# A change to a kernel

A Trainium2 kernel in Tile for eight cores. Each change is traced through the code before it is run; then its result is given, and at the end why.

## The inputs

From the reference program:

~~~python
kernel_name = 'mk_adj_resnorm_d1_adj_512_f7b6cd'
_drawn_inputs = setup_float32
def setup_float32(seed: int = 0):
    np.random.seed(seed)
    _w = jnp.asarray
    def _rec_inputs():
        import jax
        import jax.numpy as jnp
        _gk = jax.random.key(0)
        x = 7.34e-05 + 1 * jax.random.normal(jax.random.fold_in(_gk, 1), (16, 1024, 512), jnp.float32)
        _a = jax.random.bernoulli(jax.random.fold_in(_gk, 2), 0.03125, (1024, 1024))
        _a = jnp.logical_or(_a, jnp.swapaxes(_a, -1, -2))
        _a = jnp.logical_or(_a, jnp.eye(1024, dtype=bool))
        _af = _a.astype(jnp.float32)
        adj = _af
        return x, adj
    x, adj = _rec_inputs()
    def _L0_gnn_setup():
        import jax, jax.numpy as jnp
        import numpy as np
        B, N, D, H = (16, 1025, 512, 8)
        LN_EPS = 1e-05
        def _make_mask(key, n):
            n_proto = n - 1
            adj = jax.random.bernoulli(key, 0.03, (n_proto, n_proto)).astype(jnp.float32)
            adj = jnp.clip(adj + adj.T + jnp.eye(n_proto, dtype=jnp.float32), 0.0, 1.0)
            mask = jnp.zeros((n, n), dtype=jnp.float32)
            mask = mask.at[0, :].set(1.0).at[:, 0].set(1.0)
            mask = mask.at[1:, 1:].set(adj)
            return mask
        key = jax.random.key(0)
        ks = jax.random.split(key, 7)
        s = 1.0 / np.sqrt(D)
        return {'x': jax.random.normal(ks[0], (B, N, D), dtype=jnp.float32), 'w_qkv': jax.random.uniform(ks[1], (D, 3 * D), dtype=jnp.float32, minval=-s, maxval=s), 'w_proj': jax.random.uniform(ks[2], (D, D), dtype=jnp.float32, minval=-s, maxval=s), 'b_proj': jnp.zeros((D,), dtype=jnp.float32), 'ln_gamma': jnp.ones((D,), dtype=jnp.float32), 'ln_beta': jnp.zeros((D,), dtype=jnp.float32), 'attn_mask': _make_mask(ks[3], N)}
    _L0_gnn_all = _L0_gnn_setup()
    _L0_gnn_in = {k: v for k, v in _L0_gnn_all.items() if k in ('w_qkv', 'w_proj', 'b_proj', 'ln_gamma', 'ln_beta', )}
    del _L0_gnn_all
    return {
        "x": x,
        "adj": adj,
        "L0_gnn_w_qkv": _L0_gnn_in["w_qkv"],
        "L0_gnn_w_proj": _L0_gnn_in["w_proj"],
        "L0_gnn_b_proj": _L0_gnn_in["b_proj"],
        "L0_gnn_ln_gamma": _L0_gnn_in["ln_gamma"],
        "L0_gnn_ln_beta": _L0_gnn_in["ln_beta"],
    }
def setup_float32(seed=0):
    import zlib
    import numpy as np
    out = dict(_drawn_inputs(seed))
    spreads = {'L0_gnn_b_proj': (0.0, 0.1), 'L0_gnn_ln_gamma': (1.0, 0.2), 'L0_gnn_ln_beta': (0.0, 0.1)}
    factors = {}
    for name, (base, spread) in spreads.items():
        noise = np.random.default_rng([zlib.crc32(name.encode()), seed]).standard_normal(out[name].shape)
        drawn = base * np.exp(spread * noise) if base else spread * noise
        out[name] = jnp.asarray(drawn.astype(out[name].dtype))
    for name, factor in factors.items():
        out[name] = (out[name] * factor).astype(out[name].dtype)
    return out
def setup_inputs():
    return {k: jnp.asarray(v).astype(jnp.bfloat16) for k, v in setup_float32(0).items()}
~~~

## The kernel

This version passes the check below.

~~~python
import concourse.bass as bass
import concourse.tile as tile
from concourse import mybir
from concourse.libnrt import ArmIdentity
from concourse.kernels.custom_comms.mesh import tile_mesh_allgather_device
from concourse.kernels.custom_comms.operand import get_peer_info
BF = mybir.dt.bfloat16
F32 = mybir.dt.float32
ALU = mybir.AluOpType
ACTF = mybir.ActivationFunctionType
D = 512
N = 1024
H = 8
HD = 64
NT = 8
KT = 4
EPS = 1e-5
SAFE = 70.0
SLACK = 1.08
def input_shard_spec():
    return {"x": (("core_a", "core_b", "hbm"), None, None), "adj": (("core_a", "core_b", "hbm"), None)}
def kernel(tc, ins, outs):
    nc = tc.nc
    x, adj = ins["x"], ins["adj"]
    wqkv, wproj = ins["L0_gnn_w_qkv"], ins["L0_gnn_w_proj"]
    bproj, gam, bet = ins["L0_gnn_b_proj"], ins["L0_gnn_ln_gamma"], ins["L0_gnn_ln_beta"]
    out = outs[0]
    import contextlib
    with contextlib.ExitStack() as st:
        const = st.enter_context(tc.tile_pool(name="const", bufs=1))
        ptp = st.enter_context(tc.tile_pool(name="ptp", bufs=3))
        work = st.enter_context(tc.tile_pool(name="work", bufs=2))
        small = st.enter_context(tc.tile_pool(name="small", bufs=8))
        ps_s = st.enter_context(tc.tile_pool(name="ps_s", bufs=3, space=bass.MemoryType.PSUM))
        ps_av = st.enter_context(tc.tile_pool(name="ps_av", bufs=1, space=bass.MemoryType.PSUM))
        ps_m = st.enter_context(tc.tile_pool(name="ps_m", bufs=1, space=bass.MemoryType.PSUM))
        CHUNKS = [(0, 0, 4), (0, 4, 4), (1, 0, 4), (1, 4, 2), (1, 6, 1), (1, 7, 1)]
        PIECES = [(0, 0, 4), (1, 0, 4), (2, 0, 4), (3, 0, 2), (4, 0, 1), (5, 0, 1)]
        early = [False]
        def mtile(shape, dtype, name):
            if early[0]:
                return ps_s.tile(shape, dtype, name=name, tag="S")
            return ps_m.tile(shape, dtype, name=name, tag="m")
        recv = [nc.dram_tensor(f"recv{q}", [8, 128, n, D], BF, kind="Internal") for q, (_, _, n) in enumerate(PIECES)]
        xs = const.tile([128, 2, NT, D], BF, name="xs")
        wq = const.tile([128, KT, 3 * D], BF, name="wq")
        wp = const.tile([128, KT, D], BF, name="wp")
        adjb = const.tile([128, N], BF, name="adjb")
        adjbT = const.tile([128, NT * 128], BF, name="adjbT")
        adjT = const.tile([128, 8, NT * 128], BF, name="adjT")
        ident = const.tile([128, 128], BF, name="ident")
        gb = const.tile([128, D], BF, name="gb")
        bb = const.tile([128, D], BF, name="bb")
        be = const.tile([128, D], BF, name="be")
        xr = x[:, :, :].rearrange("b (t p) d -> b p t d", p=128)
        wr = wqkv[:, :].rearrange("(k p) c -> p k c", p=128)
        warm = const.tile([128, 512], BF, name="warm")
        nc.vector.memset(warm[:], 0.0)
        nc.sync.dma_start(out=xs[:, 0, 0:2, :], in_=xr[0, :, 0:2, :])
        nc.scalar.dma_start(out=wq[:, :, 0:2 * D], in_=wr[:, :, 0:2 * D])
        nc.sync.dma_start(out=xs[:, 0, 2:4, :], in_=xr[0, :, 2:4, :])
        nc.sync.dma_start(out=xs[:, 0, 4:8, :], in_=xr[0, :, 4:8, :])
        nc.sync.dma_start(out=adjb[:], in_=adj[:, :])
        nc.sync.dma_start(out=wq[:, :, 2 * D:], in_=wr[:, :, 2 * D:])
        def late_loads():
            nc.scalar.dma_start(out=xs[:, 1, 0:4, :], in_=xr[1, :, 0:4, :])
            nc.scalar.dma_start(out=xs[:, 1, 4:8, :], in_=xr[1, :, 4:8, :])
            nc.scalar.dma_start(out=wp[:], in_=wproj[:, :].rearrange("(k p) c -> p k c", p=128))
            nc.scalar.dma_start(out=gb[:], in_=gam[:].partition_broadcast(128))
            nc.scalar.dma_start(out=bb[:], in_=bproj[:].partition_broadcast(128))
            nc.scalar.dma_start(out=be[:], in_=bet[:].partition_broadcast(128))
        nc.gpsimd.memset(ident[:], 0.0)
        nc.gpsimd.affine_select(
            out=ident[:], in_=ident[:], pattern=[[-1, 128]], compare_op=ALU.not_equal,
            fill=1.0, base=0, channel_multiplier=1,
        )
        xT = [None, None]
        QT = [[None] * 4, [None] * 4]
        KTt = [[None] * 4, [None] * 4]
        V = [const.tile([128, NT, H, HD + 1], BF, name=f"V{b}") for b in range(2)]
        for b in range(2):
            nc.gpsimd.memset(V[b][:, :, :, HD:HD + 1], 1.0)
        mhalf = const.tile([128, 1], F32, name="mhalf")
        nc.gpsimd.memset(mhalf[:], -0.5)
        wpc, bbc = wp, bb
        csum = const.tile([128, KT + 1], F32, name="csum")
        cmean = const.tile([128, KT + 1], F32, name="cmean")
        def center_proj(k):
            src = wp[:, k, :] if k < KT else bb[:]
            nc.vector.tensor_reduce(out=csum[:, k:k + 1], in_=src, axis=mybir.AxisListType.X, op=ALU.add)
            nc.vector.tensor_scalar(out=cmean[:, k:k + 1], in0=csum[:, k:k + 1], scalar1=-1.0 / D, scalar2=None, op0=ALU.mult)
            nc.vector.tensor_scalar(out=src, in0=src, scalar1=cmean[:, k:k + 1], scalar2=None, op0=ALU.add)
        def xpose_x(b, t):
            if t == 0:
                xT[b] = const.tile([128, KT, N], BF, name="xT", tag="xT", bufs=2)
            ps = mtile([128, KT, 128], BF, "pxT")
            for k in range(KT):
                nc.tensor.transpose(ps[:, k, :], xs[:, b, t, k * 128:(k + 1) * 128], ident[:])
            nc.vector.tensor_copy(xT[b][:, :, t * 128:(t + 1) * 128], ps[:])
        def xpose_adj():
            ps = mtile([128, NT, 128], BF, "paT")
            for jt in range(NT):
                nc.tensor.transpose(ps[:, jt, :], adjb[:, jt * 128:(jt + 1) * 128], ident[:])
            nc.vector.tensor_scalar(out=adjbT[:], in0=ps[:].rearrange("p a b -> p (a b)"), scalar1=0.0, scalar2=None,
                                    op0=ALU.not_equal)
        ss = const.tile([128, 2, NT], F32, name="ss")
        bound = const.tile([128, 2], F32, name="bound")
        damp = const.tile([128, 2], F32, name="damp")
        quart = const.tile([1, 1], F32, name="quart")
        lam = const.tile([1, 1], F32, name="lam")
        onesr = const.tile([1, 128], BF, name="onesr")
        nc.gpsimd.memset(quart[:], 0.25)
        nc.gpsimd.memset(onesr[:], 1.0)
        GS = {}
        def x_norm_v(b, t):
            sq = work.tile([128, D], BF, name="sqx", tag="sq")
            nc.vector.scalar_tensor_tensor(out=sq[:], in0=xs[:, b, t, :], scalar=1.0, in1=xs[:, b, t, :],
                                           op0=ALU.mult, op1=ALU.mult, accum_out=ss[:, b, t:t + 1])
        def x_norm(b, t):
            sq = work.tile([128, D], BF, name="sqx", tag="sq")
            nc.scalar.activation(sq[:], xs[:, b, t, :], ACTF.Square, accum_out=ss[:, b, t:t + 1])
        def gram():
            Gt = [ps_s.tile([128, H, 64], F32, name=f"pG{w}", tag="S") for w in range(2)]
            for w in range(2):
                for h in range(H):
                    c0 = w * D + h * 64
                    for k in range(KT):
                        nc.tensor.matmul(Gt[w][0:64, h, :], wq[:, k, c0:c0 + 64], wq[:, k, c0:c0 + 64],
                                         start=(k == 0), stop=(k == KT - 1))
            GS["g"] = [const.tile([64, H, 64], BF, name=f"Gs{w}") for w in range(2)]
            nc.vector.tensor_copy(GS["g"][0][:], Gt[0][0:64])
            nc.scalar.copy(GS["g"][1][:], Gt[1][0:64])
        def gram2():
            g = GS["g"]
            At = [ps_s.tile([128, H, 64], F32, name=f"pA{w}", tag="S") for w in range(2)]
            for w in range(2):
                for h in range(H):
                    nc.tensor.matmul(At[w][0:64, h, :], g[w][:, h, :], g[1 - w][:, h, :], start=True, stop=True)
            GS["a"] = [const.tile([64, H, 64], BF, name=f"As{w}") for w in range(2)]
            nc.vector.tensor_copy(GS["a"][0][:], At[0][0:64])
            nc.scalar.copy(GS["a"][1][:], At[1][0:64])
        def gram3():
            a_ = GS["a"]
            A2 = mtile([128, H, 64], F32, "pA2")
            for h in range(H):
                nc.tensor.matmul(A2[0:64, h, :], a_[1][:, h, :], a_[0][:, h, :], start=True, stop=True)
            r = small.tile([64, H], F32, name="gr", bufs=1)
            nc.vector.tensor_reduce(out=r[:], in_=A2[0:64], axis=mybir.AxisListType.X, op=ALU.add,
                                    apply_absolute_value=True)
            r1 = small.tile([64, 1], BF, name="gr1", bufs=1)
            nc.vector.tensor_reduce(out=r1[:], in_=r[:], axis=mybir.AxisListType.X, op=ALU.max)
            GS["r"] = r1
        def gram4():
            l4 = mtile([1, 64], F32, "pl4")
            nc.tensor.matmul(l4[:], GS["r"][:], ident[0:64, 0:64], start=True, stop=True)
            l1 = small.tile([1, 1], F32, name="gl1", bufs=1)
            nc.vector.tensor_reduce(out=l1[:], in_=l4[:], axis=mybir.AxisListType.X, op=ALU.max)
            nc.gpsimd.tensor_tensor(out=lam[:], in0=l1[:], in1=quart[:], op=ALU.pow)
        def shift1(b):
            m = small.tile([128, 1], BF, name="xm", bufs=1)
            nc.vector.tensor_reduce(out=m[:], in_=ss[:, b, :], axis=mybir.AxisListType.X, op=ALU.max)
            px = mtile([1, 128], F32, "pxm")
            nc.tensor.matmul(px[:], m[:], ident[:], start=True, stop=True)
            x2 = small.tile([1, 1], F32, name="x2", bufs=1)
            nc.vector.tensor_reduce(out=x2[:], in_=px[:], axis=mybir.AxisListType.X, op=ALU.max)
            GS["x", b] = small.tile([1, 1], BF, name="xl", bufs=1)
            nc.vector.tensor_tensor(out=GS["x", b][:], in0=x2[:], in1=lam[:], op=ALU.mult)
        def shift2(b):
            pc = mtile([128, 1], F32, "pc")
            nc.tensor.matmul(pc[:], onesr[:], GS["x", b][:], start=True, stop=True)
            nc.vector.tensor_scalar(out=bound[:, b:b + 1], in0=pc[:], scalar1=0.125 * SLACK, scalar2=SAFE,
                                    op0=ALU.mult, op1=ALU.max)
            r = small.tile([128, 1], F32, name="rb", bufs=1)
            nc.vector.reciprocal(r[:], bound[:, b:b + 1])
            nc.vector.tensor_scalar(out=damp[:, b:b + 1], in0=r[:], scalar1=SAFE, scalar2=1.0, op0=ALU.mult, op1=ALU.min)
        def proj_qk(b, hp, which, half, damped=True):
            ps = mtile([128, 512], F32, "pqk")
            c0 = which * D + hp * 128
            for k in range(KT):
                nc.tensor.matmul(ps[:], wq[:, k, c0:c0 + 128], xT[b][:, k, half * 512:(half + 1) * 512],
                                 start=(k == 0), stop=(k == KT - 1))
            L = (QT if which == 0 else KTt)[b]
            if L[hp] is None:
                L[hp] = const.tile([128, N], BF, name=f"QK{which}_{hp}", tag=f"QK{which}_{hp}")
            dst = L[hp]
            if which == 0 and damped:
                nc.scalar.mul(dst[:, half * 512:(half + 1) * 512], ps[:], damp[:, b:b + 1])
            elif early[0]:
                nc.scalar.copy(dst[:, half * 512:(half + 1) * 512], ps[:])
            else:
                nc.vector.tensor_copy(dst[:, half * 512:(half + 1) * 512], ps[:])
        def proj_v(b, t):
            ps = mtile([128, 512], F32, "pv")
            for k in range(KT):
                nc.tensor.matmul(ps[:], xT[b][:, k, t * 128:(t + 1) * 128], wq[:, k, 2 * D:3 * D],
                                 start=(k == 0), stop=(k == KT - 1))
            nc.vector.tensor_copy(V[b][:, t, :, 0:HD], ps[:].rearrange("p (h d) -> p h d", h=H))
        units = [(ch, hp) for ch in range(len(CHUNKS)) for hp in range(4)]
        LASTU = len(units) - 1
        steps = []
        for u, (ch, hp) in enumerate(units):
            n = CHUNKS[ch][2]
            for g in range(n):
                steps.append((u, g, n))
        PT = {}
        AV = {}
        OS = {}
        OUTC = {}
        def geom(u):
            ch, hp = units[u]
            b, t0, n = CHUNKS[ch]
            return ch, b, hp, t0, n, 128 * n
        def s_group(u, g):
            ch, b, hp, t0, n, w = geom(u)
            if g == 0:
                PT[u] = ptp.tile([128, NT, 2, w], BF, name="PT", tag="PT")
            pt = PT[u]
            per = 512 // w
            pss = []
            for i in range(2):
                j0 = (2 * g + i) * per
                ps = ps_s.tile([128, 2, 512], F32, name="pS", tag="S")
                pv = ps[:].rearrange("p h (a q) -> p h a q", q=w)
                for a in range(per):
                    jt = j0 + a
                    for hh in range(2):
                        nc.tensor.matmul(
                            pv[:, hh, a, :], KTt[b][hp][hh * 64:(hh + 1) * 64, jt * 128:(jt + 1) * 128],
                            QT[b][hp][hh * 64:(hh + 1) * 64, t0 * 128:t0 * 128 + w], start=True, stop=True)
                pss.append((j0, pv))
            for j0, pv in pss:
                if per == 1:
                    nc.scalar.activation(pt[:, j0], pv[:, :, 0, :], ACTF.Exp, scale=0.125)
                else:
                    nc.scalar.activation(pt[:, j0:j0 + per].rearrange("p a h q -> p h a q"), pv, ACTF.Exp, scale=0.125)
        def mask_group(u, g):
            ch, b, hp, t0, n, w = geom(u)
            per = 512 // w
            for i in range(2):
                on_pool = i == 1 and (g < 3 if n == 4 else g == 0 and n == 2)
                eng = nc.gpsimd if on_pool else nc.vector
                if n == 1:
                    j0 = i * per
                    mk = adjT[:, t0, j0 * 128:(j0 + per) * 128].rearrange("p (a i) -> p a i", i=128)
                    pv = PT[u][:, j0:j0 + per]
                    eng.tensor_tensor(out=pv, in0=pv, in1=mk.unsqueeze(2).broadcast_to([128, per, 2, 128]), op=ALU.mult)
                    continue
                for a in range(per):
                    jt = (2 * g + i) * per + a
                    mk = adjT[:, t0:t0 + n, jt * 128:(jt + 1) * 128].unsqueeze(1).broadcast_to([128, 2, n, 128])
                    pv = PT[u][:, jt].rearrange("p h (r i) -> p h r i", i=128)
                    eng.tensor_tensor(out=pv, in0=pv, in1=mk, op=ALU.mult)
        def av_part(u, g):
            ch, b, hp, t0, n, w = geom(u)
            per = 512 // w
            if n == 4:
                heads, jts, first, last = (g // 2,), range(4 * (g % 2), 4 * (g % 2) + 4), g % 2 == 0, g % 2 == 1
            else:
                heads, jts, first, last = (0, 1), range(2 * g * per, 2 * (g + 1) * per), g == 0, g == n - 1
            nh = len(heads)
            if first:
                pav = ps_av.tile([128, 512], F32, name="pAV", tag="av")
                AV[u] = pav[:, 0:nh * n * (HD + 1)].rearrange("p (h i d) -> p h i d", h=nh, d=HD + 1)
            for jt in jts:
                for i, hh in enumerate(heads):
                    for it in range(n):
                        nc.tensor.matmul(
                            AV[u][:, i, it, :], PT[u][:, jt, hh, it * 128:(it + 1) * 128],
                            V[b][:, jt, hp * 2 + hh, :], start=(jt == 0 and it == 0 and i == 0), stop=(jt == NT - 1),
                            skip_group_check=True)
            if last:
                if hp == 0 and heads[0] == 0:
                    OS[ch] = work.tile([128, n, D], BF, name="Osb", tag="Osb", bufs=2)
                o = OS[ch]
                r = small.tile([128, nh, n], F32, name="rz")
                nc.vector.reciprocal(r[:], AV[u][:, :, :, HD])
                c0 = hp * 128 + heads[0] * 64
                ov = o[:, :, c0:c0 + 64 * nh].rearrange("p i (h d) -> p h i d", h=nh)
                nc.vector.tensor_tensor(out=ov, in0=AV[u][:, :, :, 0:HD],
                                        in1=r[:].unsqueeze(3).broadcast_to([128, nh, n, HD]), op=ALU.mult)
        onef = const.tile([128, 1], F32, name="onef")
        nc.gpsimd.memset(onef[:], 1.0)
        def rsqrt(o, v, n):
            ve = small.tile([128, n], F32, name="ve")
            nc.vector.tensor_scalar(out=ve[:], in0=v, scalar1=EPS, scalar2=None, op0=ALU.add)
            nc.gpsimd.tensor_tensor(out=o, in0=ve[:], in1=mhalf[:].broadcast_to([128, n]), op=ALU.pow)
        LN = {}
        def ln_T(key, tiles, evac):
            n = len(tiles)
            pT = mtile([128, n, KT, 128], BF, "pOT")
            for i, o_t in enumerate(tiles):
                for k in range(KT):
                    nc.tensor.transpose(pT[:, i, k, :], o_t[:, k * 128:(k + 1) * 128], ident[:])
            oT = work.tile([128, n, KT, 128], BF, name="oT", tag="oT")
            if evac == "act":
                nc.scalar.copy(oT[:], pT[:])
            else:
                nc.vector.tensor_copy(oT[:], pT[:])
            LN[key] = dict(oT=oT, n=n)
        def ln_proj(key, i, x_t, mode):
            L = LN[key]
            n = L["n"]
            if i == 0:
                L["oc"] = work.tile([128, n, D], BF, name="oc", tag="oc")
                L["var"] = small.tile([128, n], F32, name="var")
                L["xb"] = work.tile([128, n, D], BF, name="xb", tag="xb")
                nc.gpsimd.tensor_tensor(out=L["xb"][:], in0=x_t, in1=be[:].unsqueeze(1).broadcast_to([128, n, D]), op=ALU.add)
            oc, var = L["oc"], L["var"]
            ps = mtile([128, D], F32, "pO")
            if mode == "act":
                nc.tensor.matmul(ps[:], onesr[:], bbc[0:1, :], start=True, stop=False)
            for k in range(KT):
                nc.tensor.matmul(ps[:], L["oT"][:, i, k, :], wpc[:, k, :], start=(k == 0 and mode != "act"), stop=(k == KT - 1))
            if mode == "act":
                nc.scalar.copy(oc[:, i, :], ps[:])
            else:
                nc.vector.tensor_tensor(out=oc[:, i, :], in0=ps[:], in1=bbc[:], op=ALU.add)
            sq = work.tile([128, D], BF, name="sq", tag="sq")
            nc.scalar.activation(sq[:], oc[:, i, :], ACTF.Square, scale=float(D) ** -0.5, accum_out=var[:, i:i + 1])
        def ln1(key):
            L = LN[key]
            L["rstd"] = small.tile([128, L["n"]], F32, name="rstd")
            rsqrt(L["rstd"][:], L["var"][:], L["n"])
        def ln2(key):
            L = LN[key]
            oc, xb, n = L["oc"], L["xb"], L["n"]
            w = work.tile([128, n, D], BF, name="w", tag="w", bufs=2)
            for i in range(n):
                nc.vector.tensor_scalar(out=w[:, i, :], in0=gb[:], scalar1=L["rstd"][:, i:i + 1], scalar2=1.0,
                                        op0=ALU.mult, op1=ALU.add)
            nc.vector.tensor_tensor(out=w[:], in0=oc[:], in1=w[:], op=ALU.mult)
            nc.vector.tensor_tensor(out=xb[:], in0=w[:], in1=xb[:], op=ALU.add)
            ln_stats(L)
        def ln_stats(L):
            n = L["n"]
            stt = small.tile([128, n, 6], F32, name="stt")
            mv = small.tile([128, n, 2], F32, name="mv")
            for i in range(n):
                nc.vector.bn_stats(out=stt[:, i, :], in_=L["xb"][:, i, :])
            for i in range(n):
                nc.vector.bn_aggr(out=mv[:, i, :], in_=stt[:, i, :])
            L["mv"] = mv
            L["rs2"] = small.tile([128, n], F32, name="rs2")
            rsqrt(L["rs2"][:], mv[:, :, 1], n)
        def ln3(key, out_t):
            L = LN[key]
            for i in range(L["n"]):
                nc.vector.tensor_scalar(out=out_t[:, i, :], in0=L["xb"][:, i, :], scalar1=L["mv"][:, i, 0:1],
                                        scalar2=L["rs2"][:, i:i + 1], op0=ALU.subtract, op1=ALU.mult)
        def c_T(ch, i0, n, evac="dve"):
            ln_T((ch, i0), [OS[ch][:, i0 + i, :] for i in range(n)], evac)
        def c_proj(ch, i0, n, i, mode="dve"):
            b, t0, _ = CHUNKS[ch]
            ln_proj((ch, i0), i, xs[:, b, t0 + i0:t0 + i0 + n, :], mode)
        def c_ln(ph, ch, i0, n):
            if ph == 1:
                ln1((ch, i0))
            elif ph == 2:
                ln2((ch, i0))
            else:
                if i0 == 0:
                    OUTC[ch] = work.tile([128, CHUNKS[ch][2], D], BF, name="outc", tag="outc", bufs=2)
                ln3((ch, i0), OUTC[ch][:, i0:i0 + n, :])
        def tail(ch):
            b, t0, _ = CHUNKS[ch]
            xb = work.tile([128, 1, D], BF, name="xb", tag="xb")
            nc.gpsimd.tensor_tensor(out=xb[:, 0, :], in0=xs[:, b, t0, :], in1=be[:], op=ALU.add)
            ps = mtile([128, D], F32, "pOl")
            nc.tensor.matmul(ps[:], onesr[:], bbc[0:1, :], start=True, stop=False)
            oT = work.tile([128, KT, 128], BF, name="oTl", tag="oT")
            oTb = work.tile([128, 128], BF, name="oTb", tag="oTb", bufs=1)
            for k0, k1 in ((0, KT - 1), (KT - 1, KT)):
                pT = ps_s.tile([128, KT, 128], BF, name="pOT", tag="S")
                for k in range(k0, k1):
                    nc.tensor.transpose(pT[:, k, :], OS[ch][:, 0, k * 128:(k + 1) * 128], ident[:])
                if k0 == 0:
                    nc.scalar.copy(oT[:, 0:k1, :], pT[:, 0:k1, :])
                else:
                    nc.vector.tensor_copy(oTb[:], pT[:, k0, :])
                for k in range(k0, k1):
                    nc.tensor.matmul(ps[:], oT[:, k, :] if k0 == 0 else oTb[:], wpc[:, k, :], start=False, stop=(k == KT - 1))
            var = small.tile([128, 1], F32, name="var")
            sq = work.tile([128, D], BF, name="sq", tag="sq")
            nc.scalar.activation(sq[:], ps[:], ACTF.Square, scale=float(D) ** -0.5, accum_out=var[:])
            og = work.tile([128, D], BF, name="og", tag="oc")
            nc.vector.tensor_tensor(out=og[:], in0=ps[:], in1=gb[:], op=ALU.mult)
            xo = work.tile([128, D], BF, name="xo", tag="w", bufs=2)
            nc.vector.tensor_tensor(out=xo[:], in0=ps[:], in1=xb[:, 0, :], op=ALU.add)
            ve = small.tile([128, 1], F32, name="vel")
            nc.gpsimd.tensor_scalar(out=ve[:], in0=var[:], scalar1=EPS, scalar2=0.0, op0=ALU.add, op1=ALU.add)
            rstd = small.tile([128, 1], F32, name="rstd")
            nc.gpsimd.tensor_tensor(out=rstd[:], in0=ve[:], in1=mhalf[:], op=ALU.pow)
            nc.vector.scalar_tensor_tensor(out=xb[:, 0, :], in0=og[:], scalar=rstd[:], in1=xo[:], op0=ALU.mult, op1=ALU.add)
            L = dict(xb=xb, n=1)
            ln_stats(L)
            LN[ch, 0] = L
            c_ln(3, ch, 0, 1)
        okgath = const.tile([1, 8, 8], F32, name="okgath")
        okmine = const.tile([1, 8], F32, name="okmine")
        badi = const.tile([1, 1], mybir.dt.int32, name="badi")
        def check_rows():
            m = small.tile([1, 1], F32, name="bmax", bufs=1)
            nc.vector.tensor_reduce(out=m[:], in_=bound[0:1, :], axis=mybir.AxisListType.X, op=ALU.max)
            nc.vector.tensor_scalar(out=okmine[:], in0=m[:].broadcast_to([1, 8]), scalar1=1.0, scalar2=None, op0=ALU.mult)
        def decide():
            m = small.tile([1, 1], F32, name="mall", bufs=1)
            nc.vector.tensor_reduce(out=m[:], in_=okgath[:], axis=mybir.AxisListType.XY, op=ALU.max)
            nc.vector.tensor_scalar(out=badi[:], in0=m[:], scalar1=SAFE, scalar2=None, op0=ALU.is_gt)
        mineb = nc.dram_tensor("slow_mine", [2, N, D], BF, kind="Internal")
        everyb = nc.dram_tensor("slow_every", [8, 2, N, D], BF, kind="Internal")
        def slow_path():
            sm = ptp.tile([128, N], F32, name="sm", tag="PT")
            bias = ptp.tile([128, N], F32, name="bias", tag="PT")
            sc = ptp.tile([128, 3, N], BF, name="sc", tag="PT")
            p, msk = sc[:, 0], sc[:, 1]
            pT = sc[:, 2].rearrange("p (a b) -> p a b", a=NT)
            o = work.tile([128, D], BF, name="Oslow", tag="Osb", bufs=2)
            ot = work.tile([128, D], BF, name="outslow", tag="outc", bufs=2)
            for b in range(2):
                QT[b] = [None] * 4
                KTt[b] = [None] * 4
                for t in range(NT):
                    xpose_x(b, t)
                for hp in range(4):
                    for half in range(2):
                        proj_qk(b, hp, 0, half, False)
                        proj_qk(b, hp, 1, half)
                with tc.For_i(0, NT, 1) as r0_:
                    i0 = r0_ * 128
                    adjrow = work.tile([128, N], BF, name="adjrow", tag="adjrow", bufs=1)
                    nc.vector.tensor_copy(adjrow[:].unsqueeze(1), adjT[:, bass.ds(r0_, 1), :])
                    pm = mtile([128, NT, 128], BF, "pm")
                    for jt in range(NT):
                        nc.tensor.transpose(pm[:, jt, :], adjrow[:, jt * 128:(jt + 1) * 128], ident[:])
                    nc.vector.tensor_copy(msk, pm[:].rearrange("p a b -> p (a b)"))
                    nc.vector.tensor_scalar(out=bias[:], in0=msk, scalar1=-1.0, scalar2=1e30, op0=ALU.add, op1=ALU.mult)
                    qrow = work.tile([128, 4, 128], BF, name="qrow", tag="qrow", bufs=1)
                    for hp in range(4):
                        nc.vector.tensor_copy(qrow[:, hp, :], QT[b][hp][:, bass.ds(i0, 128)])
                    for h in range(H):
                        hp, r0 = h // 2, (h % 2) * 64
                        pS = ps_s.tile([128, 2, 512], F32, name="pSs", tag="S")
                        for half in range(2):
                            nc.tensor.matmul(pS[:, half, :], qrow[r0:r0 + 64, hp, :],
                                             KTt[b][hp][r0:r0 + 64, half * 512:(half + 1) * 512], start=True, stop=True)
                        nc.vector.tensor_tensor(out=sm[:], in0=pS[:].rearrange("p a b -> p (a b)"), in1=bias[:], op=ALU.add)
                        mx = small.tile([128, 1], F32, name="mx")
                        nc.vector.tensor_reduce(out=mx[:], in_=sm[:], axis=mybir.AxisListType.X, op=ALU.max)
                        nb = small.tile([128, 1], F32, name="nb")
                        nc.vector.tensor_scalar(out=nb[:], in0=mx[:], scalar1=-0.125, scalar2=None, op0=ALU.mult)
                        nc.scalar.activation(p, sm[:], ACTF.Exp, scale=0.125, bias=nb[:])
                        nc.vector.tensor_tensor(out=p, in0=p, in1=msk, op=ALU.mult)
                        pp = mtile([128, NT, 128], BF, "pp")
                        for jt in range(NT):
                            nc.tensor.transpose(pp[:, jt, :], sc[:, 0, jt * 128:(jt + 1) * 128], ident[:])
                        nc.vector.tensor_copy(pT, pp[:])
                        pa = ps_av.tile([128, HD + 1], F32, name="pas", tag="av")
                        for jt in range(NT):
                            nc.tensor.matmul(pa[:], sc[:, 2, jt * 128:(jt + 1) * 128], V[b][:, jt, h, :],
                                             start=(jt == 0), stop=(jt == NT - 1))
                        rr = small.tile([128, 1], F32, name="rr")
                        nc.vector.reciprocal(rr[:], pa[:, HD:HD + 1])
                        nc.vector.tensor_scalar(out=o[:, h * 64:(h + 1) * 64], in0=pa[:, 0:HD], scalar1=rr[:],
                                                scalar2=None, op0=ALU.mult)
                    xrow = work.tile([128, D], BF, name="xrow", tag="xrow", bufs=1)
                    nc.sync.dma_start(out=xrow[:], in_=x[b, bass.ds(i0, 128), :])
                    ln_T("slow", [o], "dve")
                    ln_proj("slow", 0, xrow[:].unsqueeze(1), "dve")
                    ln1("slow")
                    ln2("slow")
                    ln3("slow", ot[:].unsqueeze(1))
                    nc.sync.dma_start(out=mineb[b, bass.ds(i0, 128), :], in_=ot[:])
            tile_mesh_allgather_device(tc, everyb[:], mineb[:], replica_groups=[list(range(8))])
            nc.sync.dma_start(out=out[:, :, :].rearrange("(r b) n d -> r b n d", r=8), in_=everyb[:])
        outr = out[:, :, :].rearrange("(r b) (t p) d -> b t r p d", r=8, p=128)
        outp = out[:, :, :].rearrange("(r b) (t p) d -> b r p t d", r=8, p=128)
        NP_ = len(PIECES)
        with tc.collective(replica_groups=[list(range(8))], shared_outs=[r[:] for r in recv] + [okgath[:], adjT[:]], sems=NP_ + 2) as cc:
            def send(q):
                ch, i0, n = PIECES[q]
                b, t0, _ = CHUNKS[ch]
                t0 += i0
                for arm in tc.SwitchCoreId([mybir.EngineType.Pool, mybir.EngineType.SP], n=128):
                    rank = arm.logical % 8
                    chip = [ArmIdentity(k, n=128) for k in range(int(arm) // 8 * 8, int(arm) // 8 * 8 + 8)]
                    pas = {a.logical % 8: a.pa for a in chip}
                    src = OUTC[ch][:, i0:i0 + n, :]
                    if rank == 0:
                        inc = sum(bin(get_peer_info(pas[r], arm.pa).peer_dma_mask).count("1") for r in range(1, 8))
                        nc.sync.dma_start(out=outp[b, 0][:, t0:t0 + n, :], in_=src)
                        cc.wait_inc(cc.sems[q], inc, acquire=[recv[q][:]])
                        if n > 1:
                            for r in range(1, 8):
                                nc.sync.dma_start(out=outp[b, r][:, t0:t0 + n, :], in_=recv[q][r])
                        else:
                            nc.sync.dma_start(out=outr[b, t0, 1:8], in_=recv[q][1:8, :, 0, :])
                    else:
                        pi = get_peer_info(arm.pa, pas[0])
                        cc.remote_dma(recv[q][rank], src, remote_sem=cc.sems[q], pid=pi.peer_pid,
                                      routing_id=pi.peer_routing_id, dma_engine_mask=pi.peer_dma_mask)
            import heapq
            bg = []
            cnt = [0]
            def add(dl, cost, f, *a, est=0):
                heapq.heappush(bg, (dl, cnt[0], cost, f, a, est))
                cnt[0] += 1
            def pop(s):
                for i, t in enumerate(sorted(bg)):
                    if t[5] <= s:
                        bg.remove(t)
                        heapq.heapify(bg)
                        t[3](*t[4])
                        return t[2]
                return None
            LAG = 5
            ET = mybir.EngineType
            with tc.manual_schedule(engines={ET.PE, ET.DVE, ET.Activation, ET.Pool}):
                pw = ps_av.tile([128, 512], F32, name="pw", tag="av")
                for i in range(5):
                    nc.tensor.matmul(pw[:], warm[:, 0:128], warm[:], start=(i == 0), stop=(i == 4))
                early[0] = True
                xpose_x(0, 0)
                xpose_x(0, 1)
                x_norm(0, 0)
                x_norm(0, 1)
                pw2 = ps_av.tile([128, 512], F32, name="pw2", tag="av")
                for i in range(4):
                    nc.tensor.matmul(pw2[:], warm[:, 0:128], warm[:], start=(i == 0), stop=(i == 3))
                gram()
                xpose_x(0, 2)
                xpose_x(0, 3)
                x_norm(0, 2)
                gram2()
                x_norm_v(0, 3)
                proj_qk(0, 0, 1, 0)
                proj_qk(0, 1, 1, 0)
                xpose_x(0, 4)
                xpose_x(0, 5)
                gram3()
                x_norm(0, 4)
                x_norm_v(0, 5)
                proj_qk(0, 2, 1, 0)
                xpose_x(0, 6)
                xpose_x(0, 7)
                gram4()
                x_norm(0, 6)
                x_norm_v(0, 7)
                proj_qk(0, 3, 1, 0)
                shift1(0)
                proj_qk(0, 0, 1, 1)
                xpose_adj()
                cc.remote_dma_broadcast_einops(adjT[:], adjbT[:], remote_sem=cc.sems[NP_ + 1], repeat="R p f -> S p R f")
                cc.wait_inc(cc.sems[NP_ + 1], 16, acquire=[adjT[:]])
                shift2(0)
                proj_v(0, 0)
                proj_qk(0, 0, 0, 0)
                late_loads()
                proj_v(0, 1)
                proj_v(0, 2)
                early[0] = False
                for b in range(2):
                    for hp in range(4):
                        s0 = b * 32 + hp * 4
                        e_ = s0 - 11 if b else 0
                        if not (b == 0 and hp == 0):
                            if b:
                                add(s0 - 1, 1.05, proj_qk, b, hp, 1, 0, est=e_)
                            add(s0 - 1, 1.05, proj_qk, b, hp, 0, 0, est=e_)
                            add(s0 + 1, 1.05, proj_qk, b, hp, 1, 1, est=e_)
                        add(s0 + 15 if b == 0 else 46 + 2 * hp, 1.05, proj_qk, b, hp, 0, 1, est=e_)
                timed = {}
                def at(s, cost, f, *a):
                    timed.setdefault(s, []).append((cost, f, a))
                def gather_flag():
                    check_rows()
                    cc.remote_dma_broadcast_einops(okgath[:], okmine[:], remote_sem=cc.sems[NP_], repeat="R p f -> S p R f")
                    cc.wait_inc(cc.sems[NP_], 16, acquire=[okgath[:]])
                for t in range(8):
                    if t > 2:
                        add(LAG + t // 4 - 1, 1.05, proj_v, 0, t)
                    at(8 + t, 0.3, xpose_x, 1, t)
                    at(8 + t, 0.0, x_norm, 1, t)
                    add(18 + 2 * t, 1.05, proj_v, 1, t, est=10)
                at(18, 0.1, shift1, 1)
                at(19, 0.1, shift2, 1)
                at(22, 0.0, gather_flag)
                at(56, 0.0, decide)
                for k in range(KT + 1):
                    at(9 + 2 * k, 0.0, center_proj, k)
                nstep = len(steps)
                av_at = {}
                w_ = 0
                for s in range(nstep + LAG):
                    lag = LAG if s < 50 else (3 if s < 61 else 2)
                    n = 0
                    while w_ <= s - lag and w_ < nstep and n < 2:
                        av_at.setdefault(s, []).append(w_)
                        w_ += 1
                        n += 1
                credit = 0.0
                mk_next = 0
                for s in range(nstep + 2):
                    while bg and bg[0][0] <= s and bg[0][5] <= s:
                        credit -= pop(s)
                    if s < nstep:
                        s_group(*steps[s][:2])
                    while mk_next < nstep and mk_next <= s - (2 if s < 50 else 1):
                        mask_group(*steps[mk_next][:2])
                        mk_next += 1
                    todo = timed.pop(s, [])
                    for cost, f, a_ in todo[:1]:
                        f(*a_)
                        credit -= cost
                    if not todo and bg and credit > 0.5:
                        credit -= pop(s) or 0
                    for w_ in av_at.get(s, []):
                        u, g, n = steps[w_]
                        av_part(u, g)
                        ch, hp = units[u]
                        if g == n - 1 and hp == 3:
                            if ch < 2:
                                for i0 in (0, 2):
                                    t0 = s + 2 + 3 * i0
                                    at(t0, 0.6, c_T, ch, i0, 2)
                                    at(t0 + 2, 1.05, c_proj, ch, i0, 2, 0)
                                    at(t0 + 3, 1.05, c_proj, ch, i0, 2, 1)
                                    at(t0 + 5, 0.0, c_ln, 1, ch, i0, 2)
                                    at(t0 + 6, 0.0, c_ln, 2, ch, i0, 2)
                                    at(t0 + 8, 0.0, c_ln, 3, ch, i0, 2)
                                at(s + 18, 0.0, send, ch)
                            elif ch == 2:
                                for i0 in (0, 2):
                                    t0 = s + 1 + i0
                                    at(t0, 0.6, c_T, ch, i0, 2, "act")
                                    at(t0 + 1, 1.3, c_proj, ch, i0, 2, 0, "act")
                                    at(t0 + 2, 1.3, c_proj, ch, i0, 2, 1, "act")
                                    at(t0 + 3, 0.0, c_ln, 1, ch, i0, 2)
                                    at(t0 + 4, 0.0, c_ln, 2, ch, i0, 2)
                                    at(t0 + 5, 0.0, c_ln, 3, ch, i0, 2)
                                at(s + 9, 0.0, send, ch)
                            elif ch == 3:
                                at(s + 1, 0.6, c_T, ch, 0, 2, "act")
                                at(s + 2, 1.3, c_proj, ch, 0, 2, 0, "act")
                                at(s + 2, 1.3, c_proj, ch, 0, 2, 1, "act")
                                at(s + 3, 0.0, c_ln, 1, ch, 0, 2)
                                at(s + 4, 0.0, c_ln, 2, ch, 0, 2)
                                at(s + 5, 0.0, c_ln, 3, ch, 0, 2)
                                at(s + 5, 0.0, send, ch)
                            elif ch == 4:
                                at(s + 1, 0.3, c_T, ch, 0, 1, "act")
                                at(s + 1, 1.3, c_proj, ch, 0, 1, 0, "act")
                                at(s + 2, 0.0, c_ln, 1, ch, 0, 1)
                                at(s + 2, 0.0, c_ln, 2, ch, 0, 1)
                                at(s + 3, 0.0, c_ln, 3, ch, 0, 1)
                                at(s + 3, 0.0, send, ch)
                    for cost, f, a_ in todo[1:]:
                        f(*a_)
                        credit -= cost
                    credit = min(credit + 1.0, 1.0)
                    while bg and credit > 0:
                        r_ = pop(s)
                        if r_ is None:
                            break
                        credit -= r_
                assert not bg and not timed, (bg, timed)
                tail(5)
                send(5)
        bad = nc.values_load(badi[:], min_val=0, max_val=1, skip_runtime_bounds_check_because="the result of a comparison is 0 or 1")
        with tc.If(bad != 0):
            slow_path()
~~~

## The check

Each version is built for the chip and then run in the instruction-level simulator with its race detector on. The run must end, and the outputs must be finite and agree with the reference within bounds. A version can fail by a data race, a semaphore race, a deadlock, NaN or inf, wrong values, a read of memory that it has not written, or a refusal by the build. The simulator fills memory that was never written with NaN and refuses most reads of bytes that still belong to an earlier tile. Tile gives a tile its slot at its first write; tiles of one tag take their slots in the order in which the code first writes them, while other ready work may be reordered; a deadlock over slots is found when the kernel is built.

## Change 1, to the kernel above

~~~diff
--- before.py
+++ after.py
@@ -321,27 +321,39 @@
             L = LN[key]
             L["rstd"] = small.tile([128, L["n"]], F32, name="rstd")
             rsqrt(L["rstd"][:], L["var"][:], L["n"])
-        def ln2(key):
+        def ln2a(key):
             L = LN[key]
-            oc, xb, n = L["oc"], L["xb"], L["n"]
-            w = work.tile([128, n, D], BF, name="w", tag="w", bufs=2)
-            for i in range(n):
-                nc.vector.tensor_scalar(out=w[:, i, :], in0=gb[:], scalar1=L["rstd"][:, i:i + 1], scalar2=1.0,
+            L["w"] = work.tile([128, L["n"], D], BF, name="w", tag="w")
+            for i in range(L["n"]):
+                nc.vector.tensor_scalar(out=L["w"][:, i, :], in0=gb[:], scalar1=L["rstd"][:, i:i + 1], scalar2=1.0,
                                         op0=ALU.mult, op1=ALU.add)
-            nc.vector.tensor_tensor(out=w[:], in0=oc[:], in1=w[:], op=ALU.mult)
-            nc.vector.tensor_tensor(out=xb[:], in0=w[:], in1=xb[:], op=ALU.add)
-            ln_stats(L)
-        def ln_stats(L):
+        def ln2b(key):
+            L = LN[key]
+            nc.vector.tensor_tensor(out=L["w"][:], in0=L["oc"][:], in1=L["w"][:], op=ALU.mult)
+        def ln2c(key):
+            L = LN[key]
+            nc.vector.tensor_tensor(out=L["xb"][:], in0=L["w"][:], in1=L["xb"][:], op=ALU.add)
+        def ln2d(key, i):
+            L = LN[key]
+            if i == 0:
+                L["stt"] = small.tile([128, L["n"], 6], F32, name="stt")
+            nc.vector.bn_stats(out=L["stt"][:, i, :], in_=L["xb"][:, i, :])
+        def ln2e(key):
+            L = LN[key]
             n = L["n"]
-            stt = small.tile([128, n, 6], F32, name="stt")
             mv = small.tile([128, n, 2], F32, name="mv")
             for i in range(n):
-                nc.vector.bn_stats(out=stt[:, i, :], in_=L["xb"][:, i, :])
-            for i in range(n):
-                nc.vector.bn_aggr(out=mv[:, i, :], in_=stt[:, i, :])
+                nc.vector.bn_aggr(out=mv[:, i, :], in_=L["stt"][:, i, :])
             L["mv"] = mv
             L["rs2"] = small.tile([128, n], F32, name="rs2")
             rsqrt(L["rs2"][:], mv[:, :, 1], n)
+        def ln2(key):
+            ln2a(key)
+            ln2b(key)
+            ln2c(key)
+            for i in range(LN[key]["n"]):
+                ln2d(key, i)
+            ln2e(key)
         def ln3(key, out_t):
             L = LN[key]
             for i in range(L["n"]):
@@ -357,6 +369,22 @@
                 ln1((ch, i0))
             elif ph == 2:
                 ln2((ch, i0))
+            elif ph == "a":
+                ln2a((ch, i0))
+            elif ph == "b":
+                ln2b((ch, i0))
+            elif ph == "c":
+                ln2c((ch, i0))
+            elif ph == "bc":
+                ln2b((ch, i0))
+                ln2c((ch, i0))
+            elif ph == "d":
+                for i in range(n):
+                    ln2d((ch, i0), i)
+            elif ph in ("d0", "d1"):
+                ln2d((ch, i0), int(ph[1]))
+            elif ph == "e":
+                ln2e((ch, i0))
             else:
                 if i0 == 0:
                     OUTC[ch] = work.tile([128, CHUNKS[ch][2], D], BF, name="outc", tag="outc", bufs=2)
@@ -392,8 +420,9 @@
             nc.gpsimd.tensor_tensor(out=rstd[:], in0=ve[:], in1=mhalf[:], op=ALU.pow)
             nc.vector.scalar_tensor_tensor(out=xb[:, 0, :], in0=og[:], scalar=rstd[:], in1=xo[:], op0=ALU.mult, op1=ALU.add)
             L = dict(xb=xb, n=1)
-            ln_stats(L)
             LN[ch, 0] = L
+            ln2d((ch, 0), 0)
+            ln2e((ch, 0))
             c_ln(3, ch, 0, 1)
         okgath = const.tile([1, 8, 8], F32, name="okgath")
         okmine = const.tile([1, 8], F32, name="okmine")
@@ -608,6 +637,8 @@
                         mask_group(*steps[mk_next][:2])
                         mk_next += 1
                     todo = timed.pop(s, [])
+                    lns = [t for t in todo if t[0] == 0.0]
+                    todo = [t for t in todo if t[0] > 0.0]
                     for cost, f, a_ in todo[:1]:
                         f(*a_)
                         credit -= cost
@@ -620,24 +651,22 @@
                         if g == n - 1 and hp == 3:
                             if ch < 2:
                                 for i0 in (0, 2):
-                                    t0 = s + 2 + 3 * i0
+                                    t0 = s + 2 + 2 * i0
                                     at(t0, 0.6, c_T, ch, i0, 2)
                                     at(t0 + 2, 1.05, c_proj, ch, i0, 2, 0)
                                     at(t0 + 3, 1.05, c_proj, ch, i0, 2, 1)
-                                    at(t0 + 5, 0.0, c_ln, 1, ch, i0, 2)
-                                    at(t0 + 6, 0.0, c_ln, 2, ch, i0, 2)
-                                    at(t0 + 8, 0.0, c_ln, 3, ch, i0, 2)
-                                at(s + 18, 0.0, send, ch)
+                                    for d, ph in ((5, 1), (6, "a"), (7, "b"), (8, "c"), (9, "d0"), (10, "d1"), (11, "e"), (12, 3)):
+                                        at(t0 + d, 0.0, c_ln, ph, ch, i0, 2)
+                                at(s + 20, 0.0, send, ch)
                             elif ch == 2:
                                 for i0 in (0, 2):
                                     t0 = s + 1 + i0
                                     at(t0, 0.6, c_T, ch, i0, 2, "act")
                                     at(t0 + 1, 1.3, c_proj, ch, i0, 2, 0, "act")
                                     at(t0 + 2, 1.3, c_proj, ch, i0, 2, 1, "act")
-                                    at(t0 + 3, 0.0, c_ln, 1, ch, i0, 2)
-                                    at(t0 + 4, 0.0, c_ln, 2, ch, i0, 2)
-                                    at(t0 + 5, 0.0, c_ln, 3, ch, i0, 2)
-                                at(s + 9, 0.0, send, ch)
+                                    for d, ph in ((3, 1), (3, "a"), (4, "bc"), (5, "d"), (5, "e"), (6, 3)):
+                                        at(t0 + d, 0.0, c_ln, ph, ch, i0, 2)
+                                at(s + 10, 0.0, send, ch)
                             elif ch == 3:
                                 at(s + 1, 0.6, c_T, ch, 0, 2, "act")
                                 at(s + 2, 1.3, c_proj, ch, 0, 2, 0, "act")
@@ -662,6 +691,8 @@
                         if r_ is None:
                             break
                         credit -= r_
+                    for cost, f, a_ in lns:
+                        f(*a_)
                 assert not bg and not timed, (bg, timed)
                 tail(5)
                 send(5)
~~~

### Trace

1. The hunks, in order.
- Hunk 1: `ln2` and `ln_stats` become `ln2a`..`ln2e`; `w` and `stt` move into `L["w"]` and `L["stt"]`; tags `w`, `stt`, `mv`, `rs2`; `w` loses its explicit `bufs=2`.
- Hunk 2: `c_ln` gains phases "a", "b", "c", "bc", "d", "d0", "d1", "e".
- Hunk 3: `tail` calls `ln2d` and `ln2e` after setting `LN[ch, 0]`.
- Hunk 4: zero-cost timed items are split into `lns`.
- Hunk 5: new offsets for chunks 0 to 2; sends at s+20 and s+10.
- Hunk 6: `lns` run at the end of a step.

2. Names and shapes. `ln2a` writes `L["w"]` [128, n, 512] before `ln2b` multiplies it with `L["oc"]`; `ln2c` adds it into `L["xb"]`. `ln2d` with i=0 creates `stt` [128, n, 6], and i=1 fills the second row. `ln2e` aggregates n rows. For chunks 0 and 1, d0 then d1 covers n=2; for chunk 2, "d" loops over n=2. The arithmetic is that of the old `ln2`. In the tail, `L = dict(xb=xb, n=1)` is stored under `LN[ch, 0]` before `ln2d((ch, 0), 0)` looks it up. The slow path calls `ln2("slow")`, whose n is 1. No call of `ln_stats` remains. The instructions keep their engines and operands.

3. The tag `w`: does it still have two slots? The pool `work` has `bufs=2`, so the omitted argument gives 2, which agrees with the tail's explicit `bufs=2`. No space is added: the sizes of `w`, `stt` and `mv` are unchanged.

4. The calendar. `steps` has 16+16+16+8+4+4 = 64 entries. With lag 5, step 15 is consumed at s=20 and step 31 at s=36. At s=49 entry 44 is consumed; at s=50 the lag is 3, so 45 and 46 go, and at s=51 entries 47 and 48. Chunk 2 therefore ends at s=51. Entry 55 goes at s=58 (chunk 3). At s=61, with lag 2, 58 and 59 go (chunk 4). Entry 63 goes at s=65, the last trip of `range(66)`.

5. Phase times.
- Chunk 0, i0=0: c_T 22, proj 24 and 25, ln1 27, a 28, b 29, c 30, d0 31, d1 32, e 33, ln3 34.
- Chunk 0, i0=2: each four later, ln3 at 38; send at 40.
- Chunk 1: proj 40 and 41, a 44, c 46, ln3 50; second half proj 44 and 45, a 48, c 50, ln3 54; send 56.
- Chunk 2: c_T 52, proj 53 and 54, ln1 and a 55, bc 56, d and e 57, ln3 58; second half each two later, ln3 60; send 61.
- Chunk 3: c_T 59, proj 60, ln1 61, ln2 62, ln3 and send 63.
- Chunk 4: c_T and proj 62, ln1 and ln2 63, ln3 and send 64.

All lie below 66, so `not timed` holds.

6. Do longer lives of `xb` block its two slots? This is the sharpest deadlock question, because PE, DVE, ACT and Pool follow written order. First writes come at steps 24, 28, 40, 44, 53, 55, 60, 62, then the tail. The third (40) needs the first, finished at 34. The fourth (44) needs the second, finished at 38. The fifth (53) needs chunk 1's first, finished at 50. The sixth (55) needs chunk 1's second, whose ln3 runs at the end of 54: one step of margin. The seventh (60) needs 58; the eighth (62) needs 60, done at that step's end; the tail needs 63. Every release precedes its claimant in the written order, so no cycle forms.

7. `oc` follows the same sequence and dies at phase b, earlier than `xb`. `w` is first written at 28, 32, 44, 48, 55, 57, 62, 63 and by the tail's `xo`; last uses are 30, 34, 46, 50, 56, 58, 62, 63. Reuse at 44 follows 30, 48 follows 34, 55 follows 46, 57 follows 50, 62 follows 56, 63 follows 58. All close. `oT` is claimed at 59 after proj 54, and at 62 after proj 56. The eight-slot tags in `small` hold at most a few live keys.

8. `outc` has two slots: ln3 of i0=0 writes at 34, 50, 58, 63, 64, then the tail. Chunk 2 at 58 needs send(0), step 40. Chunk 3 at 63 needs send(1), step 56. Chunk 4 at 64 needs send(2), step 61. The tail needs send(3), step 63. Each send follows its last ln3: 38<40, 54<56, 60<61. At step 63 the list holds chunk 3's ln3 and then its send, both inserted at s=58, ahead of chunk 4's entries. The send order and its semaphores `cc.sems[q]` are unaltered.

9. `Osb`: chunk 1's second c_T moves from 44 to 42. Chunk 3 claims that slot at entry 49, s=52. Chunk 2 claims chunk 0's at entry 33, s=38, after c_T at 26. These are earlier reads, hence safer.

10. Do delayed zero-cost items reach a positive-cost reader too late? `x_norm(1, t)` runs at the end of 8+t, the last at 15; `shift1(1)` reads `ss` at 18. `center_proj` ends at 17; the first `c_proj` is at 24. `gather_flag` runs at 22, after `shift2` at 19 writes `bound`. `decide` at 56 still precedes the final `values_load`, and its `okgath` was acquired at 22. Same-key positive items never wait on an `lns` item of their own step: ln1 of each key comes after both of its projections.

11. Splitting `todo` makes the early `pop(s)` reachable in more steps. Can a background job run before its inputs or over live data? Steps 8 to 15 still carry the positive `xpose_x`, so `proj_v(1, t)` is placed there as before. From 17 on all of `xT[1]` exists. `proj_qk(1, hp, ...)` overwrites the single slot of `QK{which}_{hp}`; its `est` is 21+4hp, while the last batch-0 scores of that hp are at 19+4hp, and `damp` for batch 1 is ready at 19. `if t[5] <= s` closes this. Deadlines force every job out, so `not bg` holds. The single PSUM slot `m` is claimed and evacuated within each helper, and no LN phase keeps it.

12. Loop variables: `d`, `ph` and the `lns` tuple shadow nothing that is read later; `n` in `c_ln` is the parameter, 2. The type test `ph == 2` comes before the strings, and 3 falls to `else`.

13. Weighing. No fault is found. The riskiest access is chunk 2's second `xb` at step 55, over chunk 1's slot, whose last read is `ln3` at step 54; `at(t0 + d, 0.0, c_ln, ph, ch, i0, 2)` with d=12 and t0=42 closes it. The residual doubt is the builder's treatment of `w` with and without `bufs`, which the printed code resolves to the same two. The forecast is a pass.

Verdict before the run: it passes the check (chance of passing: 92 in 100).

### Result

The version passed the check.

## Why change 1 passed

A near version deadlocked:

~~~text
concourse.bass_interp.DeadlockException: Deadlock detected!
Tile xb_2848 (needed by I-2849, InstTensorTensor from kernel.py::307) is waiting for a slot of tag 'xb' (without tag= or offset=, a tile's tag is its name) of pool 'work' (bufs=2); all of that tag's slots are held by xb_2398, xb_2743.
Tile pAV_2973 (needed by I-2974, InstMatmult from kernel.py::267) is waiting for a slot of tag 'av' of pool 'ps_av' (bufs=1); all of that tag's slots are held by pAV_2859.
If the tiles on a line above must be live at the same time, raise bufs= for their tag or give some of them another tag.
[cut]
~~~

From that version to this one:

~~~diff
--- before.py
+++ after.py
@@ -652,5 +652,5 @@
                             if ch < 2:
                                 for i0 in (0, 2):
-                                    t0 = s + 2 + 3 * i0
+                                    t0 = s + 2 + 2 * i0
                                     at(t0, 0.6, c_T, ch, i0, 2)
                                     at(t0 + 2, 1.05, c_proj, ch, i0, 2, 0)
@@ -658,5 +658,5 @@
                                     for d, ph in ((5, 1), (6, "a"), (7, "b"), (8, "c"), (9, "d0"), (10, "d1"), (11, "e"), (12, 3)):
                                         at(t0 + d, 0.0, c_ln, ph, ch, i0, 2)
-                                at(s + 22, 0.0, send, ch)
+                                at(s + 20, 0.0, send, ch)
                             elif ch == 2:
                                 for i0 in (0, 2):
~~~

Among the tags traced in steps 6 to 8, the tightest place is tag `xb` of pool `work`, with two slots. Chunk 2's second key first writes its `xb` in `c_proj` at step 55. By then chunk 2's first key, from step 53, holds one slot, so chunk 1's second key must have given up the other. Chunk 1 ends at s=36, so `t0 = s + 2 + 2 * i0` gives 42, and its `ln3`, at offset 12, is written at the end of step 54.

In the near version `t0 = s + 2 + 3 * i0` gives 44, so that `ln3` falls in step 56, after the claim. The message fits: `xb_2848`, needed by an InstTensorTensor, waits while `xb_2398` and `xb_2743` hold both slots, likely chunk 1's second key and chunk 2's first. The claiming add is on Pool. The `rsqrt` of phase "e", also on Pool, was written at the end of step 55, behind the add, and `ln3` needs its `rs2`. So the cycle closes. The `pAV_2973` line is likely a consequence.

The kernel before the change also used `3 * i0`, but its `ln3` stood at offset 8, step 52. The rule is from the code and the message: under `manual_schedule`, the last use of a slot's old tile must not depend on an instruction written behind its next claimant on that engine.

On a chip. No chip run of this version is shown, and a pass in the simulator leaves that open.

The trace in hindsight. The forecast was right. Step 6 decided it: it asked whether the longer lives of `xb` block its two slots and found the claim at 55 against the `ln3` at 54, one step of margin. Recounting the calendar of steps 4 and 5 gives the same ends (20, 36, 51, 58, 61, 65) and the same phase times. The claim lists of steps 6 to 9 also hold. The result settles the doubt of step 13 about `w` with and without an explicit `bufs`.

To carry over. When a change stretches a stage over more steps of a hand-written schedule, recompute for each rotating tag the step of the old tile's last use and the step of the claim that reuses its slot, the boundary between differently paced chunks first.
